# A change to a kernel

A Trainium2 kernel in raw Bass. Each change is traced through the code before it is run; then its result is given, and at the end why.

## The inputs

From the reference program:

~~~python
kernel_name = 'mk_metaformer_d2_conv_nchw256_r4_e6bd26'
~~~

The reference program's inputs, by name, type and shape:

~~~text
x: float32 [8, 64, 32, 32]
L0_conv_Wq: float32 [128, 64]
L0_conv_bq: float32 [128]
L0_conv_Wk: float32 [16, 64]
L0_conv_bk: float32 [16]
L0_conv_Wv: float32 [16, 64]
L0_conv_bv: float32 [16]
L0_conv_Wout: float32 [64, 128]
L0_conv_bout: float32 [64]
L0_ffn_Wr: float32 [64, 8]
L0_ffn_br: float32 [8]
L0_ffn_W1: float32 [8, 64, 128]
L0_ffn_b1: float32 [8, 128]
L0_ffn_W2: float32 [8, 128, 64]
L0_ffn_b2: float32 [8, 64]
L0_ffn_gamma: float32 [64]
L0_ffn_beta: float32 [64]
L1_conv_weight: float32 [64, 64, 3, 3]
L1_ffn_gate_w: float32 [64, 8]
L1_ffn_gate_b: float32 [8]
L1_ffn_W1: float32 [8, 64, 128]
L1_ffn_b1: float32 [8, 128]
L1_ffn_W2: float32 [8, 128, 64]
L1_ffn_b2: float32 [8, 64]
~~~

## The kernel

This version passes the check below. Parts that the changes do not touch are left out, as marked.

~~~python
from contextlib import ExitStack
import numpy as np
import concourse.bass as bass
from concourse import mybir
F32 = mybir.dt.float32
F32R = mybir.dt.float32r
I32 = mybir.dt.int32
ALU = mybir.AluOpType
ACT = mybir.ActivationFunctionType
X = mybir.AxisListType.X
B, C, H, W = 8, 64, 32, 32
S = H * W
P = 128
TILES = S // P
PAIRS = B // 2
HEADS, KD = 8, 16
E, F = 8, 128
UNITS = 4 * PAIRS
UT_ = 2
HALF = S // 2
# ... lines 21 to 23 left out
K_ID, K_CEN, K_IC, K_HEAD, K_REV, K_PAIR, K_HL = 0, 128, 256, 512, 520, 528, 530
# ... lines 25 to 27 left out
class Steps:
    def __init__(self, eng, sem, base):
        self.eng, self.sem, self.base, self.n = eng, sem, base, 0
    def done(self, instruction):
        instruction.then_inc(self.sem, 1)
        self.n += 1
    def wait(self):
        self.eng.wait_ge(self.sem, self.base + self.n)
# ... lines 36 to 52 left out
    vec=(
        "a_normalise+1 b_probs f_gated9-1 b_first f_gated10-1 b_second b_weights f_gated11-1 a_sum+2 f_gated12-1 "
        "f_gated13-1 a_ss0+2 f_gated14-1 f_gated15-1 a_zn+2 b_residual+1 b_centre+1 f_gated0 f_gated1 b_ss+1 "
        "a_residual+2 f_gated2 f_gated3 b_normalise+1 f_gated4 a_centre+2 f_gated5 f_gated6 a_ss1+2 b_logits+1 "
        "f_gated7 f_gated8"
    ).split(),
# ... lines 59 to 65 left out
ATTENTION_PLAN = dict(
    pool=(
        "qnorm0 rstd2_2-1 qnorm1 ulo2-1 rstd2_3-1 rstd1_0+1 ulo3-1 rstd1_1+1 rstd2_0 qnorm2 ulo0 rstd2_1 qnorm3 "
# ... lines 69 to 75 stand in the diff
    ).split(),
    vec=(
# ... lines 78 to 88 stand in the diff
    ).split(),
)
# ... lines 91 to 106 left out
        for par in range(2):
# ... lines 108 to 110 left out
def pair_periods(name, parts):
    parts, plan = dict(parts), ATTENTION_PLAN[name]
    assert sorted(parts) == sorted(name for name, _ in parts_of(plan))
    for p in range(-MOST_AHEAD, PAIRS + MOST_AHEAD):
        period(p, p % 2, plan, parts,
               lambda name, p, ahead: p + ahead == 0 or 0 < p + ahead < PAIRS and not name.startswith("set_"))
def largest(vec, steps, p, n, vals, rev, m, eq, rank, q, onehot):
# ... lines 118 to 129 left out
    steps.wait()
    steps.done(vec.tensor_tensor(onehot, rank, q.unsqueeze(2).broadcast_to(wide), ALU.is_equal))
def without(vec, steps, rest, first, probs):
    steps.wait()
    steps.done(vec.scalar_tensor_tensor(rest, first, -2.0, probs, ALU.mult, ALU.add))
def build(nc, x, consts, wqb, bq2, wkv, bkv, wout, bout2, wr, br, w1a, b1a, w2ta, b2ta, gammab, betab,
          wconv, wcs, gw, gbb, w1b, b1b, w2b, b2b, selb, out):
    ctx = ExitStack()
    with ctx:
        def sb(name, shape, dt=F32):
            return ctx.enter_context(nc.sbuf_tensor(name, shape, dt))
# ... lines 141 to 144 left out
        K = sb("K", [P, K_N])
        ident = K[:, K_ID:K_ID + P]
        cen = K[:, K_CEN:K_CEN + P]
        ic = K[:, K_IC:K_IC + 256]
# ... lines 149 to 153 left out
        ones_r = sb("ones_r", [C, P], F32R)
        ones = sb("ones", [E, P])
# ... lines 156 to 168 stand in the diff
        W1A = sb("W1A", [P, E, 2, F], F32R)
        B1A = sb("B1A", [F, E])
        HB = sb("HB", [F, 2, HALF])
        W2TA = HB[0:C, :, :].rearrange("p a (e f) -> p (a e) f", f=F)
        W2A = sb("W2A", [F, E, C])
        B2TA = sb("B2TA", [C, E])
        B2A = sb("B2A", [E, C])
        GAMMA = sb("GAMMA", [P, C])
        BETA = sb("BETA", [P, C])
# ... lines 178 to 193 left out
        XC = sb("XC", [P, PAIRS, S])
        T = sb("T", [P, B, TILES, C])
        U = sb("U", [P, B, TILES, C])
        UTR = sb("UTR", [P, B, S], F32R)
        XR = T[:, :, :, :].rearrange("p (q i) t c -> p q (i t c)", i=2)
# ... lines 199 to 204 left out
        XN = sb("XN", [P, 2, S])
# ... lines 206 to 224 left out
        pow_half = sb("pow_half", [P, 2 * TILES])
# ... lines 226 to 234 left out
        WI = sb("WI", [P, B, 4])
# ... lines 236 to 241 left out
        HA = XC[:, 0:2, :]
        ZA, SQA, ZN, ZG = (tiles(XN[:, k // 2, (k % 2) * HALF:(k % 2 + 1) * HALF]) for k in range(4))
        ssA = sb("ssA", [P, TILES])
        varA = sb("varA", [P, TILES])
# ... lines 246 to 251 stand in the diff
        VP = sb("VP", [P, 2, H + 2, W + 2], F32R)
        CV = sb("CV", [P, HALF])
# ... lines 254 to 267 left out
        CWT = CWTB[0:32, :].rearrange("p (k n) -> p k n", k=2)
        HG = XC[:, 2:4, :].rearrange("p a (k n) -> p (a k) n", k=2)
        ZC = QS[:, 1, :]
# ... lines 271 to 283 stand in the diff
            "b_elo", "b_eT", "b_et", "b_gate", "b_lg", "b_exp", "b_top", "b_cw", "b_cwT", "b_cwt",
            "f_h", "f_gelu", "f_cw", "f_hg", "f_start", "f_w2", "f_out", "f_stored",
# ... lines 286 to 288 left out
        Q_BANK, QT_BANK, AT_BANK, UT_BANK = (2, 3), 4, (5, 6), 7
        A_BANK, B_BANK, V_BANK, H_BANK, CW_BANK, ACC_BANK = 0, 1, 2, (3, 4), (5, 6), 7
        def image(tile, b):
# ... lines 292 to 310 stand in the diff
                sp.dma_start(dst, src).then_inc(s["ld_ffn1"], 16)
            for dst, src, step, sig in ((WCstage, wconv, SET_W1A, "ld_conv"), (WCS, wcs, SET_SIGNS, "ld_conv"),
                                        (W1stage[:, :, :], w1b, SET_CONV, "ld_w1b"),
                                        (SELstage, selb, SET_W1B, "ld_sel")):
                sp.wait_ge(s["set_dve"], step)
                sp.dma_start(dst, src).then_inc(s[sig], 16)
            with sp.Fori(0, B) as b:
                sp.wait_ge(s["f_out"], b + 1)
                sp.dma_start(out[bass.ds(b, 1), :, :].rearrange("a c n -> c (a n)"), OUT).then_inc(s["f_stored"], 16)
# ... lines 320 to 326 stand in the diff
                pool.wait_ge(s[var_sem], k)
                pool.tensor_tensor(out_, var, pow_half[:, 0:n], ALU.pow).then_inc(s[rstd_sem], 1)
            def rstd1(h):
                def part(p, par):
                    cols = slice(h * TILES, (h + 1) * TILES)
                    rstd(var1[:, cols], rstd1_[:, cols], TILES, 2 * p + h + 1, "var1", "rstd1")
                return part
            def qnorm(g):
                def part(p, par):
                    n = 4 * p + g
                    pool.wait_ge(s["rqsum"], n + 1)
                    q = QS[:, n % 2, :].rearrange("p (g d) -> p g d", d=KD)
                    pool.tensor_tensor(q, q, rqsum[:, n % 2, :].unsqueeze(2).broadcast_to([P, 32, KD]), ALU.mult)\
                        .then_inc(s["qnorm"], 1)
                return part
            def rstd2_(g):
                def part(p, par):
                    n = 4 * p + g
                    rstd(var2[:, n % 2, :], rstd2[:, n % 2, :], 4, n + 1, "var2", "rstd2")
                return part
            def ulo(g):
                def part(p, par):
                    n, k = 4 * p + g, g % 2
# ... lines 350 to 369 stand in the diff
                                   B2A_b[:, bass.ds(b, 1), :].broadcast_to([P, TILES, C]),
                                   ALU.add).then_inc(s["u_biased"], 1)
# ... lines 372 to 378 left out
        def _(pe):
# ... lines 380 to 389 stand in the diff
                    ins.then_inc(s["centred"], 1)
                return part
            def xn_to_channels(h):
                def part(p, par):
                    pe.wait_ge(s["xn_tok"], 2 * p + h + 1)
                    for t in range(4 * h, 4 * h + 4):
                        ins = pe.transpose(SA[:, t * P:(t + 1) * P], XNT[:, t, :], ident)
                    ins.then_inc(s["xnT"], 1)
                return part
            def keys_values(h):
# ... lines 400 to 406 stand in the diff
            def kv_to_tokens(p, par):
                pe.wait_ge(s["kexp"], p + 1)
                for t in range(TILES):
                    ins = pe.transpose(SA[:, t * C:(t + 1) * C], KV[:, t * P:(t + 1) * P], ident[0:C, 0:C])
# ... lines 411 to 416 left out
            def context_turned(p, par):
                pe.wait_ge(s["z"], 2 * (p + 1))
                mm(ps[:, 0, 0:32], Z[:, :, :].rearrange("p h e -> p (h e)"), ident[0:32, 0:32], start=True, stop=True)\
                    .then_inc(s["ctxT"], 1)
            def context_out(p, par):
# ... lines 422 to 430 stand in the diff
                    n = 4 * p + g
# ... lines 432 to 447 stand in the diff
                def part(p, par):
                    n = 4 * p + g
                    pe.wait_ge(s["qnorm"], n + 1)
                    if n >= 1:
                        pe.wait_ge(s["qT"], n)
                    for r in range(4):
                        ins = pe.transpose(ps[:, QT_BANK, r * P:(r + 1) * P], QS[:, n % 2, r * P:(r + 1) * P], ident)
                    ins.then_inc(s["qT_ps"], 1)
                return part
            def residual(g):
                def part(p, par):
# ... lines 459 to 472 stand in the diff
            def attend(g):
# ... lines 474 to 483 left out
            def u_to_channels(g):
                def part(p, par):
                    n = 4 * p + g
                    pe.wait_ge(s["ulo"], n + 1)
                    if n >= 1:
                        pe.wait_ge(s["uT"], n)
                    for r in range(4):
                        ins = pe.transpose(ps[:, UT_BANK, r * P:(r + 1) * P].bitcast(F32R),
# ... lines 492 to 503 stand in the diff
                            ("context_out", context_out)]
# ... lines 505 to 507 left out
            pe.wait_ge(s["ld_ffn0"], LD_FFN0)
            pe.wait_ge(s["qT"], UNITS)
            pe.wait_ge(s["qsub"], UNITS)
            for e in range(E):
                ins = mm(ps[:, Q_BANK[0], e * C:(e + 1) * C], W2TA[:, e, :], ic[0:C, C:P], start=True, stop=True)
            ins.then_inc(s["set_w2"], 1)
            mm(ps[0:E, Q_BANK[1], 0:C], B2TA[:, :], ic[0:C, C:P], start=True, stop=True).then_inc(s["set_w2"], 1)
            rp = steps_of(pe, s["router_pe"])
            r_ps = ps[:, QT_BANK, :]
            pe.wait_ge(s["router_dve"], RD_U8)
            rp.done(mm(r_ps[0:E, 0:E], u8[:, :], WR[:, :], start=True, stop=True))
            pe.wait_ge(s["router_dve"], RD_P1)
            rp.done(mm(r_ps[0:E, 0:E], ones[:, 0:E], R[:, 1, :], start=True, stop=True))
            pe.wait_ge(s["router_dve"], RD_D2)
            rp.done(mm(ps[:, UT_BANK, 0:4 * B], ones[:, :], D2[:, :, :].rearrange("p b k -> p (b k)"),
                       start=True, stop=True))
            pe.wait_ge(s["router_dve"], RD_WD)
            rp.done(pe.transpose(r_ps[0:E, 0:E], R[:, 12, :], ident[0:E, 0:E]))
            pe.wait_ge(s["router_dve"], RD_WDT)
            pe.wait_ge(s["set_b2ev"], 1)
# ... lines 528 to 557 left out
                def part(b, par):
                    pe.wait_ge(s["a_vlo"], b + 1)
                    ge(pe, s["a_img"], 2 * b + h)
                    for j in range(4):
                        ins = pe.transpose(ps[:, V_BANK, j * P:(j + 1) * P].bitcast(F32R),
                                           VS[:, 4 * h + j].rearrange("p k c -> p (k c)"), ident_r[:, :])
                    ins.then_inc(s["a_vT"], 1)
# ... lines 565 to 585 left out
                def part(b, par):
                    pe.wait_ge(s["b_elo"], b + 1)
                    if h == 1:
                        pe.wait_ge(s["b_et"], 2 * b + 1)
                    for j in range(4):
                        ins = pe.transpose(ps[:, B_BANK, j * P:(j + 1) * P].bitcast(F32R),
                                           ES[:, 2 * j + h].rearrange("p k c -> p (k c)"), ident_r[:, :])
                    ins.then_inc(s["b_eT"], 1)
# ... lines 594 to 601 left out
                def part(b, par):
                    pe.wait_ge(s["b_cw"], 2 * (b + 1))
                    if h == 1:
                        pe.wait_ge(s["b_cwt"], 2 * b + 1)
                    for j in range(4):
                        ins = pe.transpose(ps[0:32, B_BANK, j * P:(j + 1) * P].bitcast(F32R),
                                           CWS[:, 4 * h + j].rearrange("p k e -> p (k e)"), ident_r[:, :])
                    ins.then_inc(s["b_cwT"], 1)
# ... lines 610 to 613 left out
                def part(b, par):
                    if m == 0:
                        pe.wait_ge(s["b_cwt"], 2 * (b + 1))
                    ge(pe, s["f_gelu"], 16 * b + m - 1)
                    for w in range(2):
                        ins = mm(ps[:, H_BANK[m % 2], :], W1B[:, e, w, :], ET[:, par, c * HALF:(c + 1) * HALF],
                                 start=(w == 0), stop=(w == 1))
                    ins.then_inc(s["f_h"], 1)
# ... lines 622 to 624 left out
                def part(b, par):
                    ge(pe, s["f_hg"], 16 * b + m - 1)
                    mm(ps[:, CW_BANK[m % 2], :], SEL[:, e, :], CWT[:, par, c * HALF:(c + 1) * HALF],
                       start=True, stop=True).then_inc(s["f_cw"], 1)
# ... lines 629 to 639 left out
                def part(b, par):
                    pe.wait_ge(s["f_hg"], 16 * b + 2 * e + 2)
                    for c in range(2):
                        ins = mm(acc[c * C:(c + 1) * C, :], W2B[:, e, :], HG[:, (2 * e + c) % 4, :],
                                 start=False, stop=(e == E - 1), skip_group_check=True)
                    ins.then_inc(s["f_w2"], 1)
                return part
            pe.wait_ge(s["set_dve"], SET_F1)
# ... lines 648 to 659 left out
        def _(vec):
            vr = vec.tensor_reduce
            tt = vec.tensor_tensor
            st = steps_of(vec, s["set_dve"])
            def split(hi, lo, whole):
# ... lines 665 to 685 stand in the diff
                split(W1A[:, :, 0, :], W1A[:, :, 1, :], W1stage[:, :, :])
                assert st.n == SET_W1A
            def set_conv(p, par):
                vec.wait_ge(s["ld_conv"], 16)
                st.done(vec.tensor_scalar(WCstage, WCstage, 0.0, 2.0, ALU.is_gt, ALU.mult))
                st.wait()
# ... lines 692 to 695 left out
                vec.wait_ge(s["ld_conv"], 32)
                st.done(vr(CSCALE[:, :], WCS, X, ALU.add, apply_absolute_value=True))
                st.wait()
                st.done(vec.tensor_scalar(CSCALE[:, :], CSCALE[:, :], 1.0 / (C * TAPS), None, ALU.mult))
                assert st.n == SET_CONV
            def set_layer1(p, par):
                vec.wait_ge(s["ld_w1b"], 16)
                split(W1B[:, :, 0, :], W1B[:, :, 1, :], W1stage[:, :, :])
                assert st.n == SET_W1B
                vec.wait_ge(s["ld_ffn1"], LD_FFN1)
                split(GW[:, 0, :], GW[:, 1, :], GWstage[:, :])
                split(B2hi[:, :], B2lo[:, :], B2stage[:, :])
                st.wait()
                vec.wait_ge(s["memsets"], 5)
                st.done(vec.tensor_scalar(B2lo[:, :], B2lo[:, :], hlmask[:, 1:2], None, ALU.mult))
                st.wait()
                st.done(vec.scalar_tensor_tensor(B2B[:, C:2 * C], f32(B2hi[:, :]), hlmask[:, 0:1], B2lo[:, :],
                                                 ALU.mult, ALU.add))
                vec.wait_ge(s["ld_sel"], 16)
                st.done(vec.tensor_copy(SEL[:, :, :], SELstage))
                assert st.n == SET_F1, st.n
            def variance(ss, var, eps, k, ss_sem, var_sem):
                vec.wait_ge(s[ss_sem], k)
# ... lines 719 to 725 stand in the diff
                return part
            def sum_squares1(h):
                def part(p, par):
                    vec.wait_ge(s["sq1"], 2 * p + h + 1)
                    cols = slice(h * TILES, (h + 1) * TILES)
                    vr(ss1[:, cols], SQ1[:, 4 * h:4 * h + 4, :].rearrange("p t (b c) -> p (t b) c", b=2), X, ALU.add)\
                        .then_inc(s["ss1"], 1)
                    variance(ss1[:, cols], var1[:, cols], LN_C_EPS, 2 * p + h + 1, "ss1", "var1")
                return part
            def normalise1(h):
                def part(p, par):
                    vec.wait_ge(s["rstd1"], 2 * p + h + 1)
                    tt(XNT[:, 4 * h:4 * h + 4, :].rearrange("p t (b c) -> p (t b) c", b=2), tiles(ps[:, h, :]),
                       rstd1_[:, h * TILES:(h + 1) * TILES].unsqueeze(2).broadcast_to([P, TILES, C]), ALU.mult)\
                        .then_inc(s["xn_tok"], 1)
# ... lines 741 to 744 left out
            def key_norm(p, par):
# ... lines 746 to 748 left out
                vec.tensor_scalar(r01[:, :], pairmask, rksum[:, 0:1], None, ALU.mult).then_inc(s["rk"], 1)
# ... lines 750 to 757 left out
            def block_diagonal(p, par):
# ... lines 759 to 763 left out
            def query_max(g):
                def part(p, par):
# ... lines 766 to 773 left out
                    tt(QS[:, n % 2, :].rearrange("p (g d) -> p g d", d=KD), q,
                       qmax[:, :].unsqueeze(2).broadcast_to([P, 32, KD]), ALU.subtract).then_inc(s["qsub"], 1)
# ... lines 776 to 786 left out
            def sum_squares2(g):
                def part(p, par):
                    n = 4 * p + g
                    vec.wait_ge(s["sq2"], n + 1)
                    vr(ss2[:, n % 2, :], SQ2[:, n % 2], X, ALU.add).then_inc(s["ss2"], 1)
                    variance(ss2[:, n % 2, :], var2[:, n % 2, :], LN_T_EPS, n + 1, "ss2", "var2")
                return part
            def normalise2(g):
                def part(p, par):
                    n, k = 4 * p + g, g % 2
                    a = ps[:, AT_BANK[k], :].rearrange("p (j b x c) -> p b j x c", j=UT_, b=2, x=2)
# ... lines 798 to 807 stand in the diff
                    vec.tensor_copy(US[:, k, :, 0, :].rearrange("p (j b) c -> p b j c", b=2),
                                    U[:, 2 * p:2 * p + 2, UT_ * g:UT_ * g + UT_, :]).then_inc(s["uhi"], 1)
                return part
# ... lines 811 to 817 stand in the diff
                             ("query_max", query_max), ("query_sum", query_sum), ("sum_squares2_", sum_squares2),
                             ("normalise2_", normalise2))])
            rd = steps_of(vec, s["router_dve"])
            vec.wait_ge(s["uT"], UNITS)
            rd.done(vr(u8[:, :], usum[:, :, :], X, ALU.add))
            assert rd.n == RD_U8
            vec.wait_ge(s["router_pe"], 1)
            rd.done(vec.scalar_tensor_tensor(R[:, 0, :], ps[0:E, QT_BANK, 0:E], 1.0 / S, BR[:, :], ALU.mult, ALU.add))
            def softmax(src, dst, m, a_step):
                rd.wait()
                rd.done(vr(RV[:, m], R[:, src, :], X, ALU.max, negate=True))
                vec.wait_ge(s["router_act"], a_step)
                rd.done(vec.reciprocal(RV[:, m + 2], RV[:, m + 1]))
                rd.wait()
# ... lines 832 to 834 left out
            vec.wait_ge(s["router_pe"], 2)
            rd.done(vec.tensor_scalar(R[:, 3, :], ps[0:E, QT_BANK, 0:E], float(S), CAPACITY, ALU.mult, ALU.max))
            rd.done(vec.tensor_scalar(R[:, 5, :], ps[0:E, QT_BANK, 0:E], float(S), CAPACITY, ALU.mult, ALU.is_gt))
            rd.wait()
            rd.done(vec.reciprocal(R[:, 4, :], R[:, 3, :]))
            rd.wait()
            rd.done(vec.tensor_scalar(R[:, 4, :], R[:, 4, :], CAPACITY, -1.0, ALU.mult, ALU.add))
            rd.wait()
# ... lines 843 to 892 left out
            def split_tokens(whole, parts, b, hi, lo, read):
                ge(vec, s[read], 2 * b)
                vec.tensor_copy(parts[:, :, 0, :], whole[:, :, :]).then_inc(s[hi], 1)
                vec.wait_ge(s[hi], b + 1)
                tt(parts[:, :, 1, :], whole[:, :, :], f32(parts[:, :, 0, :]), ALU.subtract).then_inc(s[lo], 1)
            def a_sum(b, par):
                vec.wait_ge(s["a_zT"], b + 1)
                vec.wait_ge(s["u_biased"], b + 1)
                tt(by_pairs(ZA), paired(ps[:, A_BANK, :]), by_pairs(image(U, b)), ALU.add).then_inc(s["a_z"], 1)
            def a_sum_squares(k):
                def part(b, par):
                    vec.wait_ge(s["a_sq"], 2 * b + k + 1)
                    vr(ssA[:, :], SQA[:, :, :], X, ALU.add).then_inc(s["a_ss"], 1)
                    variance(ssA[:, :], varA[:, :], (LN_T_EPS, LN_C_EPS)[k], 2 * b + k + 1, "a_ss", "a_var")
                return part
            def a_zn(b, par):
                vec.wait_ge(s["a_rstd"], 2 * b + 1)
                tt(ZN[:, :, :], ZA[:, :, :], bcast(rstdA[:, :]), ALU.mult).then_inc(s["a_zn"], 1)
                vec.wait_ge(s["a_zn"], b + 1)
# ... lines 912 to 918 stand in the diff
                vr(sumA[:, :], TA[:, :, :], X, ALU.add).then_inc(s["a_sum"], 1)
                vec.wait_ge(s["a_sum"], b + 1)
                vec.scalar_tensor_tensor(XA[:, :, :], bcast(sumA[:, :]), -1.0 / C, TA[:, :, :], ALU.mult, ALU.add)\
                    .then_inc(s["a_xc"], 1)
            def a_normalise(b, par):
                vec.wait_ge(s["a_rstd"], 2 * b + 2)
                tt(V[:, :, :], XA[:, :, :], bcast(rstdA[:, :]), ALU.mult).then_inc(s["a_v"], 1)
                vec.wait_ge(s["a_v"], b + 1)
                split_tokens(V, VS, b, "a_vhi", "a_vlo", "a_vT")
            def b_residual(b, par):
                vec.wait_ge(s["b_cvT"], b + 1)
                tt(TF[:, par], by_pairs(TA[:, :, :]), paired(ps[:, B_BANK, :]), ALU.add).then_inc(s["b_t"], 1)
            def b_centre(b, par):
                vec.wait_ge(s["b_t"], b + 1)
                vr(sumB[:, :], TF[:, par].rearrange("p j h c -> p (j h) c"), X, ALU.add).then_inc(s["b_sum"], 1)
# ... lines 934 to 937 left out
            def b_sum_squares(b, par):
                vec.wait_ge(s["b_sq"], b + 1)
                vr(ssB[:, :], SQB[:, :, :], X, ALU.add).then_inc(s["b_ss"], 1)
# ... lines 941 to 984 left out
            def f_gated(m):
                def part(b, par):
                    vec.wait_ge(s["f_gelu"], 16 * b + m + 1)
                    vec.wait_ge(s["f_cw"], 16 * b + m + 1)
                    ge(vec, s["f_w2"], 8 * b + m // 2 - 1)
                    tt(HG[:, m % 4, :], HB[:, m % 2, :], ps[:, CW_BANK[m % 2], :], ALU.mult).then_inc(s["f_hg"], 1)
# ... lines 991 to 999 left out
        def _(act):
            av = act.activation
            def square1(h):
                def part(p, par):
                    act.wait_ge(s["centred"], 2 * p + h + 1)
                    av(SQ1[:, 4 * h:4 * h + 4, :].rearrange("p t c -> p (t c)"), ps[:, h, :], ACT.Square)\
                        .then_inc(s["sq1"], 1)
                return part
            def channels1(h):
                def part(p, par):
# ... lines 1010 to 1016 stand in the diff
                    act.wait_ge(s["kv_ps"], 2 * p + h + 1)
                    if p >= 1:
                        act.wait_ge(s["kvT_ps"], p)
                    av(KV[:, h * HALF:(h + 1) * HALF], ps[0:C, h, :], ACT.Identity, bias=BKV[:, 0:1])\
                        .then_inc(s["kv"], 1)
# ... lines 1022 to 1026 left out
            def tokens_kv(p, par):
                act.wait_ge(s["kvT_ps"], p + 1)
                av(KVT[:, :, :].rearrange("p t c -> p (t c)"), SA[:, 0:TILES * C], ACT.Copy).then_inc(s["kvT"], 1)
            def outputs(p, par):
# ... lines 1031 to 1033 left out
                av(M[:, p % 2].rearrange("p i n -> p (i n)"), ps[:, 1, 0:2 * P], ACT.Copy).then_inc(s["m"], 1)
            def query_exp(g):
                def part(p, par):
                    n = 4 * p + g
                    act.wait_ge(s["qsub"], n + 1)
                    av(QS[:, n % 2, :], QS[:, n % 2, :], ACT.Exp).then_inc(s["qexp"], 1)
                return part
            def query_channels(g):
                def part(p, par):
                    n = 4 * p + g
                    act.wait_ge(s["qT_ps"], n + 1)
                    if n >= 2:
                        act.wait_ge(s["att"], n - 1)
                    av(QT[:, n % 2].rearrange("p r n -> p (r n)"), ps[:, QT_BANK, :], ACT.Copy).then_inc(s["qT"], 1)
                return part
            def residual(g):
                def part(p, par):
# ... lines 1051 to 1059 left out
                    ins.then_inc(s["t_res"], 1)
                return part
            def u_channels(g):
                def part(p, par):
                    n = 4 * p + g
                    act.wait_ge(s["uT_ps"], n + 1)
                    src = ps[:, UT_BANK, :].rearrange("p (j b n) -> p j b n", j=UT_, b=2)
                    for i in range(2):
                        ins = av(UTR[:, 2 * p + i, UT_ * g * P:UT_ * (g + 1) * P].rearrange("p (j n) -> p j n", n=P),
# ... lines 1069 to 1078 stand in the diff
                             ("query_exp", query_exp), ("query_channels", query_channels), ("residual", residual),
                             ("u_channels", u_channels))])
            act.wait_ge(s["set_w2"], 2)
            av(W2A[:, :, :].rearrange("p e c -> p (e c)"), ps[:, Q_BANK[0], :], ACT.Copy).then_inc(s["set_w2ev"], 1)
            av(B2A[:, :], ps[0:E, Q_BANK[1], 0:C], ACT.Copy).then_inc(s["set_b2ev"], 1)
            act.wait_ge(s["router_dve"], RD_MAX1)
            av(R[:, 1, :], R[:, 0, :], ACT.Exp, bias=RV[:, 0], accum_out=RV[:, 1]).then_inc(s["router_act"], 1)
            act.wait_ge(s["router_dve"], RD_MAX2)
            av(R[:, 7, :], R[:, 6, :], ACT.Exp, bias=RV[:, 3], accum_out=RV[:, 4]).then_inc(s["router_act"], 1)
            act.wait_ge(s["router_dve"], RD_DIFF)
            av(RV[:, 8], RV[:, 10], ACT.Exp, scale=-1.0).then_inc(s["router_act"], 1)
            av(gelu_table[:, :], R[:, 1, 0:1], ACT.Gelu)
            def a_select(b, par):
                ge(act, s["a_z_ps"], b)
                for k in range(2):
# ... lines 1094 to 1096 left out
                    av(W2S[:, k, :], W2A[:, bass.ds(e, 1), :].rearrange("p a c -> p (a c)"), ACT.Copy,
                       scale=WI[:, bass.ds(b, 1), k:k + 1].rearrange("p a k -> p (a k)")).then_inc(s["a_sel"], 1)
            def a_gelu(n):
                def part(b, par):
                    k, c = n // 2, n % 2
                    if n == 0:
                        act.wait_ge(s["a_sel"], 2 * (b + 1))
                    act.wait_ge(s["a_h"], 4 * b + n + 1)
                    av(HA[:, k, c * HALF:(c + 1) * HALF], ps[:, A_BANK, :], ACT.Gelu, bias=B1S[:, k:k + 1])\
                        .then_inc(s["a_gelu"], 1)
# ... lines 1107 to 1111 left out
                def part(b, par):
                    act.wait_ge(s[("a_z", "a_xc")[k]], b + 1)
                    av(SQA[:, :, :], (ZA, XA)[k][:, :, :], ACT.Square).then_inc(s["a_sq"], 1)
                return part
            def a_image(h):
                def part(b, par):
                    act.wait_ge(s["a_vT"], 2 * b + h + 1)
                    if h == 0:
                        ge(act, s["b_conv"], b - 1)
                    av(VP[:, par, h + 1:h + H:2, 1:W + 1],
                       ps[:, V_BANK, :].rearrange("p (y x) -> p y x", x=W), ACT.Copy).then_inc(s["a_img"], 1)
# ... lines 1123 to 1130 left out
                def part(b, par):
                    act.wait_ge(s["b_eT"], 2 * b + h + 1)
                    av(ET[:, par, h * HALF:(h + 1) * HALF], ps[:, B_BANK, :], ACT.Copy).then_inc(s["b_et"], 1)
# ... lines 1134 to 1138 left out
                def part(b, par):
                    act.wait_ge(s["b_cwT"], 2 * b + h + 1)
                    av(CWT[:, par, h * HALF:(h + 1) * HALF], ps[0:32, B_BANK, :], ACT.Copy)\
                        .then_inc(s["b_cwt"], 1)
                return part
            def f_gelu(m):
                def part(b, par):
                    act.wait_ge(s["f_h"], 16 * b + m + 1)
                    ge(act, s["f_hg"], 16 * b + m - 1)
                    av(HB[:, m % 2, :], ps[:, H_BANK[m % 2], :], ACT.Gelu, bias=B1B[:, m // 2:m // 2 + 1])\
                        .then_inc(s["f_gelu"], 1)
# ... lines 1150 to 1178 left out
def constants():
# ... lines 1180 to 1183 left out
    for i in range(2):
        rows = slice(i * C, (i + 1) * C)
# ... lines 1186 to 1197 left out
def kernel(**inputs):
# ... lines 1199 to 1206 left out
    for i in range(2):
        rows = slice(i * C, (i + 1) * C)
# ... lines 1209 to 1215 left out
    bout2 = np.zeros((C, C), np.float32)
# ... lines 1217 to 1220 left out
    arrays = dict(
        x=a["x"].reshape(B, C, S), consts=k, wqb=wqb, bq2=bq2, wkv=wkv, bkv=bkv, wout=a["L0_conv_Wout"],
        bout2=bout2, wr=twice(a["L0_ffn_Wr"]), br=np.tile(a["L0_ffn_br"], (B, 1)),
        w1a=twice(a["L0_ffn_W1"].transpose(1, 0, 2)), b1a=a["L0_ffn_b1"].T,
        w2ta=a["L0_ffn_W2"].transpose(2, 0, 1), b2ta=a["L0_ffn_b2"].T,
        gammab=np.tile(a["L0_ffn_gamma"], (P, 1)), betab=np.tile(a["L0_ffn_beta"], (P, 1)),
# ... lines 1227 to 1239 left out
~~~

## The check

Each version is built for the chip and then run in the instruction-level simulator with its race detector on. The run must end, and the outputs must be finite and agree with the reference within bounds. A version can fail by a data race, a semaphore race, a deadlock, NaN or inf, wrong values, a read of memory that it has not written, or a refusal by the build. The simulator fills memory that was never written with NaN and refuses most reads of bytes that still belong to an earlier tile. The race detector takes semaphore waits and drains, with what follows from them, as order. Queue order serves between TensorE's matmuls and transposes, except in the row-tile case below; on another engine it does not order a compute instruction's write after an earlier compute instruction's read, whatever the distance. It also counts as data races, when nothing orders them, two engines on one PSUM bank and 32-partition quadrant, reads included; two matmuls from different row tiles of one tiling mode into one bank and quadrant; and two Pool instructions in which different Q7 cores both read or both write the same 16 partitions, the cores being counted from each operand's start partition. A wait on an engine's compute instruction covers its earlier compute instructions. Most reads of SBUF or PSUM bytes last written under another tensor's name are refused, padding included.

## Change 1, to the kernel above

~~~diff
--- before.py
+++ after.py
@@ -69,7 +69,7 @@
         "ulo1"
     ).split(),
     pe=(
-        "set_outputs+1 residual0 attend0 q_to_channels1 residual1 u_to_channels2-1 xn_to_channels0+1 attend1 "
+        "set_fold+1 set_outputs+1 residual0 attend0 q_to_channels1 residual1 u_to_channels2-1 xn_to_channels0+1 attend1 "
         "queries0+1 xn_to_channels1+1 u_to_channels3-1 keys_values0+1 q_to_channels2 keys_values1+1 residual2 "
         "attend2 queries1+1 u_to_channels0 q_to_channels3 residual3 kv_to_tokens+1 queries2+1 context+1 "
         "queries3+1 context_turned+1 attend3 centre0+2 context_out+1 u_to_channels1 q_to_channels0+1 centre1+2"
@@ -78,11 +78,11 @@
         "sum_squares2_0 normalise1_1+1 query_max3 order_rows0+2 normalise2_0 set_bo+1 order_rows1+2 query_max0+1 "
         "sum_squares2_1 query_sum3 key_max+1 normalise2_1 query_max1+1 query_sum0+1 key_norm+1 sum_squares2_2 "
         "query_sum1+1 pick_context+1 normalise2_2 block_diagonal+1 set_layer0+1 set_layer1-1 set_conv "
-        "sum_squares2_3 sum_squares1_0+2 query_max2+1 normalise2_3 sum_squares1_1+2 normalise1_0+2 set_bq+2 "
+        "sum_squares2_3 sum_squares1_0+2 query_max2+1 normalise2_3 set_fold+2 sum_squares1_1+2 normalise1_0+2 "
         "query_sum2+1"
     ).split(),
     act=(
-        "channels1_1+1 query_channels2 keys_values0+1 keys_values1+1 u_channels3-1 residual2 query_exp0+1 "
+        "set_fold+1 channels1_1+1 query_channels2 keys_values0+1 keys_values1+1 u_channels3-1 residual2 query_exp0+1 "
         "key_exp+1 query_channels3 query_exp1+1 tokens_kv+1 set_outputs+1 square1_0+2 u_channels0 residual3 "
         "outputs+1 u_channels1 query_channels0+1 square1_1+2 query_exp2+1 residual0+1 query_channels1+1 "
         "channels1_0+2 u_channels2 residual1+1 query_exp3+1"
@@ -156,13 +156,16 @@
         WQB = sb("WQB", [P, 256])
         BQ2 = sb("BQ2", [C, P])
         CWTB = sb("CWTB", [C, 2 * S], F32R)
-        BQR = CWTB[:, 0:512]
+        row0 = sb("row0", [P, 1])
+        row0_64 = sb("row0_64", [P, 1])
+        other = sb("other", [P, 1])
+        row32 = sb("row32", [P, 1])
         WKV = sb("WKV", [P, C])
         BKV = sb("BKV", [C, 1])
         WOUT = sb("WOUT", [C, P])
         BOUT2 = sb("BOUT2", [C, C])
         WOC = sb("WOC", [P, P])
-        BOR = CWTB[:, 512:1024]
+        BOR = CWTB[:, 0:256]
         WR = sb("WR", [P, E])
         BR = sb("BR", [E, E])
         W1stage = sb("W1stage", [P, E, F])
@@ -246,6 +249,8 @@
         rstdA = sb("rstdA", [P, TILES])
         sumA = sb("sumA", [P, TILES])
         TA = sb("TA", [P, TILES, C])
+        FOLD = TA[:, 0:2, :].rearrange("p t c -> p (t c)")
+        BOB = TA[0:C, 2:4, :].rearrange("p t c -> p (t c)")
         XA = XNT[:, :, 0:C]
         V = XNT[:, :, C:P]
         VS = US[:, :, :, :, :].rearrange("p k r a c -> p (k r) a c")
@@ -271,13 +276,13 @@
         OUT = W1stage[0:C, :, :].rearrange("p a n -> p (a n)")
         ps = ctx.enter_context(nc.psum_tensor("ps", [P, 8, HALF], F32))
         s = {name: sem(name) for name in (
-            "ld_const", "ld_x0", "ld_x", "ld_att", "ld_ffn0", "ld_conv", "ld_ffn1", "ld_w1b", "ld_sel", "memsets", "set_dve", "set_w2",
-            "set_woc", "set_bo", "set_wocev", "set_w2ev", "set_b2ev",
+            "ld_const", "ld_x0", "ld_x1", "ld_x2", "ld_x3", "ld_att", "ld_ffn0", "ld_conv", "ld_ffn1", "ld_w1b", "ld_sel", "memsets", "set_dve", "set_w2",
+            "set_woc", "set_bo", "set_wocev", "set_w2ev", "set_b2ev", "set_fold", "set_folded",
             "x", "centred", "sq1", "ss1", "var1", "rstd1", "xn_tok", "xnT", "xn", "kv_ps", "kv", "kmax", "kexp",
             "rk", "kvT_ps", "kvT", "ctx", "z", "ctxT", "bd", "m_ps", "m",
             "q_ps", "qmax", "qsub", "qexp", "qsum", "rqsum", "qnorm", "qT_ps", "qT", "at_open", "att", "t_res", "sq2",
             "ss2", "var2", "rstd2", "u", "uhi", "ulo", "uT_ps", "uT",
-            "router_dve", "router_pe", "router_act", "u_biased", "t_beta",
+            "router_dve", "router_pe", "router_act", "u_biased",
             "a_sel", "a_h", "a_gelu", "a_z_ps", "a_zc", "a_zT", "a_z", "a_sq", "a_ss", "a_var", "a_rstd", "a_zn", "a_zg", "a_t",
             "a_sum", "a_xc", "a_v", "a_vhi", "a_vlo", "a_vT", "a_img",
             "b_conv", "b_cv", "b_cvT", "b_t", "b_sum", "b_xc", "b_sq", "b_ss", "b_var", "b_rstd", "b_en", "b_ehi",
@@ -292,19 +297,22 @@
             return tile[:, bass.ds(b, 1), :, :].rearrange("p a t c -> p (a t) c")
         def f32(ap):
             return ap.bitcast(F32)
-        SET_BQ, SET_BO, SET_W1A, SET_SIGNS, SET_CONV, SET_W1B, SET_F1 = 3, 5, 7, 9, 11, 13, 20
-        LD_ATT, LD_FFN0, LD_FFN1 = 6 * 16, 8 * 16, 5 * 16
+        SET_FOLD, SET_BO, SET_W1A, SET_SIGNS, SET_CONV, SET_W1B, SET_F1 = 6, 11, 13, 15, 17, 19, 26
+        LD_ATT, LD_FFN0, LD_FFN1 = 7 * 16, 7 * 16, 5 * 16
         @block.sync
         def _(sp):
             xp = x.rearrange("(q i) c n -> q (i c) n", i=2)
             sp.dma_start(K[:, :], consts).then_inc(s["ld_const"], 16)
             sp.dma_start(XR[:, 0, :], xp[0]).then_inc(s["ld_x0"], 16)
             for dst, src in ((WKV[:, :], wkv), (BKV[:, :], bkv), (WQB[:, :], wqb), (BQ2[:, :], bq2),
-                             (WOUT[:, :], wout), (BOUT2[:, :], bout2)):
+                             (WOUT[:, :], wout), (BOUT2[:, :], bout2), (BETA[:, :], betab)):
                 sp.dma_start(dst, src).then_inc(s["ld_att"], 16)
-            sp.dma_start(XR[:, 1:PAIRS, :], xp[1:PAIRS].rearrange("q p n -> p q n")).then_inc(s["ld_x"], 16)
+            for p in range(1, PAIRS):
+                for h in range(2):
+                    sp.dma_start(XC[:, p, h * HALF:(h + 1) * HALF].rearrange("p (y x) -> p y x", x=W),
+                                 xp[p].rearrange("p (y h x) -> p h y x", h=2, x=W)[:, h]).then_inc(s[f"ld_x{p}"], 16)
             for dst, src in ((WR[:, :], wr), (BR[:, :], br), (W1stage[:, :, :], w1a), (B1A[:, :], b1a),
-                             (W2TA[:, :, :], w2ta), (B2TA[:, :], b2ta), (GAMMA[:, :], gammab), (BETA[:, :], betab)):
+                             (W2TA[:, :, :], w2ta), (B2TA[:, :], b2ta), (GAMMA[:, :], gammab)):
                 sp.dma_start(dst, src).then_inc(s["ld_ffn0"], 16)
             for dst, src in ((GWstage[:, :], gw), (GBB[:, :, :], gbb), (B1B[:, :], b1b),
                              (W2B[:, :, :], w2b), (B2stage[:, :], b2b)):
@@ -320,7 +328,7 @@
             sp.wait_ge(s["f_stored"], 16 * B)
         @block.gpsimd
         def _(pool):
-            for tile, value in ((pow_half[:, :], -0.5), (ones[:, :], 1.0), (f32(ones_r[:, :]), 1.0),
+            for tile, value in ((pow_half[:, :], -0.5), (ones[:, :], 1.0), (f32(ones_r[:, :]), 1.0 / HEADS),
                                 (f32(VP[:, :, :, :]), 0.0), (f32(B2B[:, :]), 0.0), (f32(WC[:, :, :, :]), 0.0)):
                 pool.memset(tile, value).then_inc(s["memsets"], 1)
             def rstd(var, out_, n, k, var_sem, rstd_sem):
@@ -350,20 +358,13 @@
                     pool.wait_ge(s["uhi"], n + 1)
                     hi = f32(US[:, k, :, 0, :]).rearrange("p (j b) c -> p b j c", b=2)
                     lo = US[:, k, :, 1, :].rearrange("p (j b) c -> p b j c", b=2)
-                    for i in range(2):
-                        ins = pool.tensor_tensor(lo[:, i], U[:, 2 * p + i, UT_ * g:UT_ * g + UT_, :], hi[:, i],
-                                                 ALU.subtract)
-                    ins.then_inc(s["ulo"], 1)
+                    pool.tensor_tensor(lo, U[:, 2 * p:2 * p + 2, UT_ * g:UT_ * g + UT_, :], hi, ALU.subtract)\
+                        .then_inc(s["ulo"], 1)
                 return part
             pool.wait_ge(s["memsets"], 1)
             pair_periods("pool", [(f"rstd1_{h}", rstd1(h)) for h in range(2)]
                          + [(f"{name}{g}", part(g)) for g in range(4)
                             for name, part in (("qnorm", qnorm), ("rstd2_", rstd2_), ("ulo", ulo))])
-            pool.wait_ge(s["ld_ffn0"], LD_FFN0)
-            pool.wait_ge(s["t_res"], UNITS)
-            with pool.Fori(0, B) as b:
-                pool.tensor_tensor(image(T, b), image(T, b), BETA[:, :].unsqueeze(1).broadcast_to([P, TILES, C]),
-                                   ALU.add).then_inc(s["t_beta"], 1)
             pool.wait_ge(s["router_dve"], RD_B2)
             with pool.Fori(0, B) as b:
                 pool.tensor_tensor(image(U, b), image(U, b),
@@ -380,10 +381,11 @@
             mm = pe.matmul
             def centre(h):
                 def part(p, par):
-                    pe.wait_ge(s["x"], 2 * p + h + 1)
                     if p == 0:
+                        pe.wait_ge(s["x"], h + 1)
                         pe.wait_ge(s["ld_const"], 16)
                     else:
+                        pe.wait_ge(s[f"ld_x{p}"], 2 * 16)
                         pe.wait_ge(s[("bd", "m")[h]], p)
                     for t in range(4 * h, 4 * h + 4):
                         ins = mm(SA[:, t * P:(t + 1) * P], XC[:, p, t * P:(t + 1) * P], cen, start=True, stop=True)
@@ -400,7 +402,7 @@
                 def part(p, par):
                     pe.wait_ge(s["xn"], 2 * p + h + 1)
                     if p == 0:
-                        pe.wait_ge(s["ld_att"], LD_ATT)
+                        pe.wait_ge(s["set_folded"], 2)
                     mm(ps[0:C, h, :], WKV[:, :], XN[:, p % 2, h * HALF:(h + 1) * HALF], start=True, stop=True)\
                         .then_inc(s["kv_ps"], 1)
                 return part
@@ -422,9 +424,12 @@
                 pe.wait_ge(s["bd"], p + 1)
                 if p == 0:
                     pe.wait_ge(s["set_wocev"], 1)
+                    pe.wait_ge(s["set_dve"], SET_BO)
+                    pe.wait_ge(s["memsets"], 3)
+                mm(ps[:, 1, 0:2 * P], ones_r[:, :], BOR, start=True, stop=False, skip_group_check=True)
                 for i in range(2):
                     ins = mm(ps[:, 1, i * P:(i + 1) * P], BD[:, i].rearrange("p h d -> p (h d)"), WOC[:, :],
-                             start=True, stop=True)
+                             start=False, stop=(i == 1), skip_group_check=True)
                 ins.then_inc(s["m_ps"], 1)
             def queries(g):
                 def part(p, par):
@@ -432,16 +437,13 @@
                     q = ps[:, Q_BANK[n % 2], :]
                     pe.wait_ge(s["xn"], 2 * p + g // 2 + 1)
                     if n == 0:
-                        pe.wait_ge(s["ld_att"], LD_ATT)
-                        pe.wait_ge(s["set_dve"], SET_BQ)
-                        pe.wait_ge(s["memsets"], 5)
+                        pe.wait_ge(s["set_folded"], 2)
                     if n >= 2:
                         pe.wait_ge(s["qsub"], n - 1)
-                    mm(q, ones_r[:, :], BQR, start=True, stop=False)
                     for j in range(UT_):
                         t = UT_ * g + j
                         ins = mm(q[:, j * 256:(j + 1) * 256], XN[:, p % 2, t * P:(t + 1) * P], WQB[:, :],
-                                 start=False, stop=(j == UT_ - 1))
+                                 start=True, stop=True)
                     ins.then_inc(s["q_ps"], 1)
                 return part
             def q_to_channels(g):
@@ -459,14 +461,13 @@
                     n = 4 * p + g
                     a = ps[:, AT_BANK[n % 2], :]
                     if n == 0:
-                        pe.wait_ge(s["set_dve"], SET_BO)
+                        pe.wait_ge(s["set_folded"], 2)
                         pe.wait_ge(s["set_wocev"], 1)
                     if n >= 2:
                         pe.wait_ge(s["u"], n - 1)
-                    mm(a, ones_r[:, :], BOR, start=True, stop=False, skip_group_check=True)
                     for j in range(UT_):
                         t = UT_ * g + j
-                        ins = mm(a[:, j * 256:(j + 1) * 256], XC[:, p, t * P:(t + 1) * P], ic, start=False, stop=False,
+                        ins = mm(a[:, j * 256:(j + 1) * 256], XC[:, p, t * P:(t + 1) * P], ic, start=(j == 0), stop=False,
                                  skip_group_check=True)
                     ins.then_inc(s["at_open"], 1)
                 return part
@@ -492,12 +493,17 @@
                                            US[:, n % 2, r].rearrange("p k c -> p (k c)"), ident_r[:, :])
                     ins.then_inc(s["uT_ps"], 1)
                 return part
+            def set_fold(p, par):
+                pe.wait_ge(s["set_dve"], SET_FOLD)
+                pe.wait_ge(s["ld_att"], LD_ATT)
+                mm(ps[:, 5, 0:256], FOLD, WQB[:, :], start=True, stop=True)
+                mm(ps[:, 5, 256:256 + C], FOLD, WKV[:, :], start=True, stop=True).then_inc(s["set_fold"], 1)
             def set_outputs(p, par):
                 pe.wait_ge(s["ld_const"], 16)
                 pe.wait_ge(s["ld_att"], LD_ATT)
                 mm(ps[:, 6, 0:P], WOUT[:, :], ic[0:C, 0:P], start=True, stop=True).then_inc(s["set_woc"], 1)
                 mm(ps[0:C, 7, 0:P], BOUT2[:, :], ic[0:C, 0:P], start=True, stop=True).then_inc(s["set_bo"], 1)
-            pair_periods("pe", [("set_outputs", set_outputs)] + [(f"{name}{h}", part(h)) for h in range(2) for name, part in (
+            pair_periods("pe", [("set_fold", set_fold), ("set_outputs", set_outputs)] + [(f"{name}{h}", part(h)) for h in range(2) for name, part in (
                                     ("centre", centre), ("xn_to_channels", xn_to_channels),
                                     ("keys_values", keys_values))]
                          + [("kv_to_tokens", kv_to_tokens), ("context", context), ("context_turned", context_turned),
@@ -665,21 +671,31 @@
                 st.done(vec.tensor_copy(hi, whole))
                 st.wait()
                 st.done(tt(lo, whole, f32(hi), ALU.subtract))
-            def bias_rows(rows, src):
-                view = rows.rearrange("p (k n) -> p k n", n=P)
-                src = src.unsqueeze(1).broadcast_to([C, 4, P])
-                st.done(vec.tensor_copy(view, src))
-                st.wait()
-                st.done(tt(view[32:C], src[32:C], f32(view[32:C]), ALU.subtract))
-            def set_bq(p, par):
+            def set_fold(p, par):
                 vec.wait_ge(s["ld_const"], 16)
                 st.done(vec.tensor_copy(ident_r[:, :], ident))
+                st.done(tt(row0[:, :], ident[:, 0:1], ident[:, C:C + 1], ALU.add))
+                st.wait()
+                st.done(vec.tensor_scalar(row0_64[:, :], row0[:, :], -float(C), None, ALU.mult))
+                st.done(vec.tensor_scalar(other[:, :], row0[:, :], -1.0, 1.0, ALU.mult, ALU.add))
+                st.done(tt(FOLD, ident, cen, ALU.subtract))
+                st.wait()
+                st.done(vec.scalar_tensor_tensor(FOLD, FOLD, row0_64[:, 0:1], ident, ALU.mult, ALU.add))
+                assert st.n == SET_FOLD
+            def set_bo(p, par):
+                st.done(tt(row32[:, :], ident[:, 0:1], ident[:, 32:33], ALU.add))
+                vec.wait_ge(s["set_bo"], 1)
                 vec.wait_ge(s["ld_att"], LD_ATT)
-                bias_rows(BQR, BQ2[:, :])
-                assert st.n == SET_BQ
-            def set_bo(p, par):
-                vec.wait_ge(s["set_bo"], 1)
-                bias_rows(BOR, ps[0:C, 7, 0:P])
+                st.done(vec.tensor_copy(BOB[:, C:P], ps[0:C, 7, C:P]))
+                st.wait()
+                st.done(vec.scalar_tensor_tensor(BOB[:, 0:C], BETA[0:C, :], row32[0:C, 0:1], ps[0:C, 7, 0:C],
+                                                 ALU.mult, ALU.add))
+                st.wait()
+                view = BOR.rearrange("p (k n) -> p k n", n=P)
+                both = BOB.unsqueeze(1).broadcast_to([C, 2, P])
+                st.done(vec.tensor_copy(view, both))
+                st.wait()
+                st.done(tt(view[32:C], both[32:C], f32(view[32:C]), ALU.subtract))
                 assert st.n == SET_BO
             def set_layer0(p, par):
                 vec.wait_ge(s["ld_ffn0"], LD_FFN0)
@@ -719,7 +735,9 @@
                 vec.tensor_scalar(var, ss, 1.0 / C, eps, ALU.mult, ALU.add).then_inc(s[var_sem], 1)
             def order_rows(h):
                 def part(p, par):
-                    vec.wait_ge(s["ld_x0" if p == 0 else "ld_x"], 16)
+                    if p > 0:
+                        return
+                    vec.wait_ge(s["ld_x0"], 16)
                     vec.tensor_copy(XC[:, p, h * HALF:(h + 1) * HALF].rearrange("p (y x) -> p y x", x=W),
                                     XR[:, p, :].rearrange("p (y h x) -> p h y x", h=2, x=W)[:, h])\
                         .then_inc(s["x"], 1)
@@ -798,10 +816,8 @@
                     r = rstd2[:, k, :].rearrange("p (j b) -> p b j", b=2)
                     vec.wait_ge(s["rstd2"], n + 1)
                     vec.wait_ge(s["t_res"], n + 1)
-                    for i in range(2):
-                        ins = tt(U[:, 2 * p + i, UT_ * g:UT_ * g + UT_, :], a[:, i, :, 1, :],
-                                 r[:, i].unsqueeze(2).broadcast_to([P, UT_, C]), ALU.mult)
-                    ins.then_inc(s["u"], 1)
+                    tt(U[:, 2 * p:2 * p + 2, UT_ * g:UT_ * g + UT_, :], a[:, :, :, 1, :],
+                       r.unsqueeze(3).broadcast_to([P, 2, UT_, C]), ALU.mult).then_inc(s["u"], 1)
                     vec.wait_ge(s["u"], n + 1)
                     if n >= 2:
                         vec.wait_ge(s["uT_ps"], n - 1)
@@ -811,7 +827,7 @@
             pair_periods("vec", [(f"{name}{h}", part(h)) for h in range(2) for name, part in (
                                      ("order_rows", order_rows), ("sum_squares1_", sum_squares1), ("normalise1_", normalise1))]
                          + [("key_max", key_max), ("key_norm", key_norm), ("pick_context", pick_context),
-                            ("block_diagonal", block_diagonal), ("set_bq", set_bq), ("set_bo", set_bo),
+                            ("block_diagonal", block_diagonal), ("set_fold", set_fold), ("set_bo", set_bo),
                             ("set_layer0", set_layer0), ("set_conv", set_conv),
                             ("set_layer1", set_layer1)]
                          + [(f"{name}{g}", part(g)) for g in range(4) for name, part in (
@@ -912,7 +928,6 @@
                 tt(ZG, ZN, GAMMA[:, :].unsqueeze(1).broadcast_to([P, TILES, C]), ALU.mult).then_inc(s["a_zg"], 1)
             def a_residual(b, par):
                 vec.wait_ge(s["a_zg"], b + 1)
-                vec.wait_ge(s["t_beta"], b + 1)
                 tt(TA[:, :, :], image(T, b), ZG[:, :, :], ALU.add).then_inc(s["a_t"], 1)
             def a_centre(b, par):
                 vec.wait_ge(s["a_t"], b + 1)
@@ -1010,7 +1025,10 @@
                     act.wait_ge(s["xnT"], 2 * p + h + 1)
                     if p >= 2:
                         act.wait_ge(s["q_ps"], 4 * (p - 2) + 2 * h + 2)
-                    av(XN[:, p % 2, h * HALF:(h + 1) * HALF], ps[:, h, :], ACT.Copy).then_inc(s["xn"], 1)
+                    if p == 0:
+                        act.wait_ge(s["set_dve"], SET_FOLD)
+                    av(XN[:, p % 2, h * HALF:(h + 1) * HALF], ps[:, h, :], ACT.Identity, bias=row0[:, 0:1],
+                       scale=other[:, 0:1]).then_inc(s["xn"], 1)
                 return part
             def keys_values(h):
                 def part(p, par):
@@ -1069,10 +1087,17 @@
                                  src[:, :, i, :], ACT.Copy, accum_out=usum[:, 2 * p + i, g:g + 1])
                     ins.then_inc(s["uT"], 1)
                 return part
+            def set_fold(p, par):
+                act.wait_ge(s["set_fold"], 1)
+                av(WQB[:, :], ps[:, 5, 0:256], ACT.Copy)
+                av(WKV[:, :], ps[:, 5, 256:256 + C], ACT.Copy).then_inc(s["set_folded"], 1)
+                act.wait_ge(s["set_folded"], 1)
+                av(WQB[0:1, 0:P], BQ2[0:1, :], ACT.Copy)
+                av(WQB[C:C + 1, P:2 * P], BQ2[0:1, :], ACT.Copy).then_inc(s["set_folded"], 1)
             def set_outputs(p, par):
                 act.wait_ge(s["set_woc"], 1)
                 av(WOC[:, :], ps[:, 6, 0:P], ACT.Copy).then_inc(s["set_wocev"], 1)
-            pair_periods("act", [("set_outputs", set_outputs)] + [(f"{name}{h}", part(h)) for h in range(2) for name, part in (
+            pair_periods("act", [("set_fold", set_fold), ("set_outputs", set_outputs)] + [(f"{name}{h}", part(h)) for h in range(2) for name, part in (
                                      ("square1_", square1), ("channels1_", channels1), ("keys_values", keys_values))]
                          + [("key_exp", key_exp), ("tokens_kv", tokens_kv), ("outputs", outputs)]
                          + [(f"{name}{g}", part(g)) for g in range(4) for name, part in (
~~~

### Trace

1. The hunks, in diff order.
 - Plans: `set_fold+1` is added to pe and act, and `set_fold+2` replaces `set_bq+2` on vec.
 - Tiles: four [P,1] tiles are added (`row0`, `row0_64`, `other`, `row32`). `BQR` goes and `BOR` shrinks to `CWTB[:, 0:256]`. `FOLD` and `BOB` are views of `TA`.
 - Semaphores: `ld_x1..3`, `set_fold`, `set_folded` come; `ld_x`, `t_beta` go. Step constants and load totals change.
 - Sync: BETA moves to `ld_att`, and pairs 1 to 3 load straight into `XC`.
 - Pool: `ones_r` becomes 1/8, `ulo` is one instruction, the beta loop goes.
 - PE: `centre`, `keys_values`, `context_out` (bank 1), `queries` (banks 2, 3), `residual` (banks 5, 6), new `set_fold` (bank 5).
 - Vector: `set_fold`, `set_bo`, `order_rows`, `normalise2`, `a_residual`. Scalar: `channels1`, `set_fold`.

2. Step counts. Vector `set_fold` does the ident_r copy (1), row0 (2), row0_64 (3), other (4), FOLD (5) and the in-place update (6), so SET_FOLD = 6. `set_bo` does row32 (7), copy (8), fused add (9), copy to BOR (10) and subtract (11), so SET_BO = 11. Later constants all rise by 6: 7→13, 9→15, 11→17, 13→19, 20→26. `ld_att` has 7 loads and `ld_ffn0` has 7, matching 7*16 each.

3. Vector hazards inside these parts. `row0` is read after `st.wait()` at 2. FOLD is rewritten after the wait at 5. In `set_bo` the wait at 8 also covers row32, the wait at 9 precedes the BOB read, and the wait at 10 precedes the in-place subtract. BETA is covered by `ld_att` and bank 7 by `set_bo` >= 1. Each read-after-write has a wait.

4. Is the fold algebra right? `ident - cen` is 1/64 over each 64-block, if `cen` is the block centring matrix its name and use indicate. Scaled by -64 on rows 0 and 64, plus ident, row 0 becomes 0 at column 0 and -1 in the rest of its block. FOLD.T @ W gives W[i] - W[0], and 0 at i = 0. Normalised channels sum to zero, so dropping channel 0 this way keeps the product. `channels1` gives x*0+1 = 1 in rows 0 and 64, and `WQB[0, 0:128]` and `WQB[64, 128:256]` receive the bias. WKV rows 0 and 64 stay 0, so the ones add nothing there. The host rows of bq2 are left out; the old hi/lo sum and `row32` point to full biases in rows 0 and 32.

5. Scalar `set_fold`. It waits `set_fold` >= 1, attached to the second matmul, which covers PE's reads of WQB and WKV. PE had waited `ld_att` 112, so the BQ2 read is ordered too. The two copies out precede `act.wait_ge(s["set_folded"], 1)`, and the row writes then bring it to 2. The output at partition 64 from input partition 0 is one start partition per operand, taken from dim 0. PE `queries` and `keys_values` wait for 2.

6. Bank 5 holds columns 0:256 and 256:320, both matmuls with start=True. The second clears bits of the bank, yet nothing accumulates there. The next PE write is `residual(0)`, n=0, which waits `set_folded` 2, after both scalar reads. Bank 7, read by Vector `set_bo`, is next written by `u_to_channels(0)`, which waits `ulo`; that follows `uhi` on Vector, later than `set_bo`.

7. Does the startup lock? Period -2: Vector runs order_rows, sum_squares1_0, set_fold (`ld_const` only), sum_squares1_1, then normalise1_0. Scalar squares both halves and stops in channels1_0 on `xnT` 1. Period -1 PE: set_fold (6 available), set_outputs, xn_to_channels0 (`xn_tok` 1), then queries0. Scalar finishes channels1_0, runs set_fold and releases queries0. Vector's `set_bo` needs only PE's set_outputs, already passed. There is no cycle.

8. `context_out`, p=0: it waits bd 1, `set_dve` 11 and memsets 3, where ones_r is the third memset. The f32r matmul opens bank 1 columns 0:256 on 128 partitions with start=True. Both BD matmuls use start=False and add where bits are set, as the Trainium skill's PSUM page describes. For p=1..3 the same start=True resets the group; `bd` still precedes it. Every row of M gains bias/8.

9. Does bias/8 sum back to the bias? Each query row has 8 heads of softmax. If each sums to 1, the total is 8 and the contribution is exact. `query_sum` is partly left out; `rqsum` with `qnorm` reads as a reciprocal of the head sum. A scale folded there would break this, but no printed line shows one.

10. Beta. BOB columns 0:64 get BETA on rows 0 and 32, plus the output bias; one gives hi, the other lo. Column order `(j b x c)` puts x=0 in T, so T gains beta and U does not. That replaces the Pool loop. The removed waits are pool's `ld_ffn0` and `t_res` UNITS, and Vector's `t_beta`. Vector still waits `t_res` n+1 in every `normalise2`, and `ld_ffn0` in set_layer0 for GAMMA. Pool's bias write to U after its own `ulo` reads is ordered through `RD_B2`, behind Vector's wait on `uT` UNITS.

11. `residual`: j=0 start=True clears the whole bank's bits and writes 0:256. j=1 start=False meets clear bits in 256:512 and overwrites. `attend` then accumulates on set bits. At n=2 the `u` >= 1 wait guards the bank.
 `queries` writes disjoint columns with complete products, so two starts lose nothing.

12. Removed PE waits. memsets 5 for `queries` also covered `ones` and VP. `context_out` now covers the first three, and `qnorm` waits cover every Pool memset, since all are issued earlier. `ident_r` is step 1, under PE's wait for 6.

13. Input loads. Two DMAs per `ld_x{p}` with a wait of 32 means both have landed in full. Source [128,16,32] with row step 64 and half offset 32 matches the old reordering. `XC` pair p has no earlier accessor. `residual` reads it on PE after `centre` of that pair. Pair 0 still goes through XR with `x` 1 and 2.

14. Merged instructions: `normalise2` takes [P,2,2,64] operands, three free dims, with r broadcast on c. `b_residual` already writes `TF[:, par]`, also three free dims. Pool's `ulo` has the same shape, all in SBUF. Step 10's order is unaffected, since one instruction now carries the increment.

15. Aliases: FOLD and BOB use separate TA columns, and `a_residual` rewrites TA long after PE's and Vector's waited reads. BOR is last read at p=3 `context_out`, before CWT writes. Growth is four tiny tiles; the space total cannot be formed.

16. No printed line yields a fault. The riskiest new access is Scalar's rewrite of WQB, closed by the `set_fold` and `set_folded` waits. The remaining doubt is numerical: the head sum and the host bias rows are left out. The forecast is a pass.

Verdict before the run: it passes the check (chance of passing: 83 in 100).

### Result

The version passed the check. It also gave the right result on a Trainium2 chip.

## Why change 1 passed

A near version failed with a semaphore race:

~~~text
SemaphoreRace: PE (I-384) waits for semaphore $102 ld_x >= 32, which can be met by SP (I-61) (incremented it to 16), SP (I-62) (incremented it to 32) and also by SP (I-65) (incremented it to 80), SP (I-66) (incremented it to 96): on hardware the wait may pass after either.
~~~

From that version to this one:

~~~diff
--- before.py
+++ after.py
@@ -277,5 +277,5 @@
         ps = ctx.enter_context(nc.psum_tensor("ps", [P, 8, HALF], F32))
         s = {name: sem(name) for name in (
-            "ld_const", "ld_x0", "ld_x", "ld_att", "ld_ffn0", "ld_conv", "ld_ffn1", "ld_w1b", "ld_sel", "memsets", "set_dve", "set_w2",
+            "ld_const", "ld_x0", "ld_x1", "ld_x2", "ld_x3", "ld_att", "ld_ffn0", "ld_conv", "ld_ffn1", "ld_w1b", "ld_sel", "memsets", "set_dve", "set_w2",
             "set_woc", "set_bo", "set_wocev", "set_w2ev", "set_b2ev", "set_fold", "set_folded",
             "x", "centred", "sq1", "ss1", "var1", "rstd1", "xn_tok", "xnT", "xn", "kv_ps", "kv", "kmax", "kexp",
@@ -311,5 +311,5 @@
                 for h in range(2):
                     sp.dma_start(XC[:, p, h * HALF:(h + 1) * HALF].rearrange("p (y x) -> p y x", x=W),
-                                 xp[p].rearrange("p (y h x) -> p h y x", h=2, x=W)[:, h]).then_inc(s["ld_x"], 16)
+                                 xp[p].rearrange("p (y h x) -> p h y x", h=2, x=W)[:, h]).then_inc(s[f"ld_x{p}"], 16)
             for dst, src in ((WR[:, :], wr), (BR[:, :], br), (W1stage[:, :, :], w1a), (B1A[:, :], b1a),
                              (W2TA[:, :, :], w2ta), (B2TA[:, :], b2ta), (GAMMA[:, :], gammab)):
@@ -386,5 +386,5 @@
                         pe.wait_ge(s["ld_const"], 16)
                     else:
-                        pe.wait_ge(s["ld_x"], 16 * 2 * p)
+                        pe.wait_ge(s[f"ld_x{p}"], 2 * 16)
                         pe.wait_ge(s[("bd", "m")[h]], p)
                     for t in range(4 * h, 4 * h + 4):
~~~

The easiest place to break was the completion count of the six pair loads that now write `XC` directly. `centre` for pair p reads `XC[:, p, ...]` after `pe.wait_ge(s[f"ld_x{p}"], 2 * 16)`. Only two DMAs increment each of `ld_x1`, `ld_x2` and `ld_x3`, by 16 each, so 32 is that semaphore's total and cannot be reached until both halves have landed.

The near version put all six DMAs on `ld_x`, total 96, and waited for `16 * 2 * p`. For p = 1 that is 32. The message says this can be met by I-61 and I-62 (16, 32) and also by I-65 and I-66 (80, 96), likely pair 3's halves. The three differing places are the semaphore list, the `then_inc` and the wait.

The deciding rule is stated by the message and by the Trainium skill's DMA page. A DMA's 16 counts come from engines that finish independently, and with several DMAs in flight on one semaphore a later one's early counts can fill an earlier one's threshold. The page reports stale data from this on trn2. No chip run of the near version is shown.

The trace in hindsight. The forecast was right. Step 13 decided it: two DMAs per `ld_x{p}` and a wait of 32, the full total. It did not spell out what one shared semaphore would have risked.

Step 7 is false in "Vector's `set_bo` needs only PE's set_outputs": it also has `vec.wait_ge(s["ld_att"], LD_ATT)`, 7 * 16 = 112. PE's `set_outputs` waits for the same count first, so no cycle follows.

Steps 4 and 9 rested partly on left-out lines: the contents of `cen`, the host bias rows and the body of `query_sum`. Step 15 left the space total open. The passing build and the correct result settle these doubts for this kernel.

To carry over. When a change splits a load into several DMAs in flight, check that each wait equals the full total of its semaphore, or that every increment it does not count is ordered after the wait or after the increments it counts; otherwise a partial threshold on a shared one can be met by later DMAs.
